# Start-up of the macaron block: constant and weight loads moved to the ACT queue, layer-norm and router scales merged into one power per part, first routing work re-interleaved

A Trainium2 kernel in raw Bass, reviewed for correctness before it was run.

## The reference

~~~python
import numpy as np
import jax
import jax.numpy as jnp
def _softmax(x, axis=-1):
    return jax.nn.softmax(x, axis=axis)
def _gelu(x):
    return jax.nn.gelu(x, approximate=True)
def _silu(x):
    return jax.nn.silu(x)
def _sigmoid(x):
    return jax.nn.sigmoid(x)
def _layernorm(x, axis=-1, eps=1e-05):
    m = jnp.mean(x, axis=axis, keepdims=True)
    v = jnp.var(x, axis=axis, keepdims=True)
    return (x - m) / jnp.sqrt(v + eps)
def _scatter_add(tgt, idx, src, axis=0):
    return tgt.at[idx].add(src)
def _segment_sum(src, seg, n):
    return jax.ops.segment_sum(src, seg, n)
kernel_name = 'mk_macaron_d1_jaxref_r8_ea3fe9'
def setup_inputs(seed: int=0):
    np.random.seed(seed)
    _w = jnp.asarray
    def _L0_attn_setup():
        import jax, jax.numpy as jnp
        import numpy as np
        import math
        WINDOW = 64
        N_HEAD = 16
        key = jax.random.key(seed)
        ks = jax.random.split(key, 5)
        B, L, D = (2, 512, 128)
        s = 0.02
        return {'x': jax.random.normal(ks[0], (B, L, D), dtype=jnp.float32), 'Wq': jax.random.normal(ks[1], (D, D), dtype=jnp.float32) * s, 'bq': jnp.zeros((D,), jnp.float32), 'Wk': jax.random.normal(ks[2], (D, D), dtype=jnp.float32) * s, 'bk': jnp.zeros((D,), jnp.float32), 'Wv': jax.random.normal(ks[3], (D, D), dtype=jnp.float32) * s, 'bv': jnp.zeros((D,), jnp.float32), 'Wo': jax.random.normal(ks[4], (D, D), dtype=jnp.float32) * s, 'bo': jnp.zeros((D,), jnp.float32)}
    _L0_attn_in = _L0_attn_setup()
    def _L0_ffn_setup():
        import jax, jax.numpy as jnp
        import numpy as np
        B, L, D = (2, 128, 128)
        HID, E, K = (256, 8, 2)
        key = jax.random.key(seed)
        ks = jax.random.split(key, 4)
        std = 0.02
        return {'x': jax.random.normal(ks[0], (B, L, D), dtype=jnp.float32), 'router_scale': jnp.ones((D,), dtype=jnp.float32), 'router_w': jax.random.normal(ks[1], (D, E), dtype=jnp.float32) * std, 'gating_w': jax.random.normal(ks[2], (E, 2, HID, D), dtype=jnp.float32) * std, 'linear_w': jax.random.normal(ks[3], (E, HID, D), dtype=jnp.float32) * std, 'per_expert_scale': jnp.ones((E,), dtype=jnp.float32)}
    _L0_ffn_in = _L0_ffn_setup()
    _d = {'L0_attn_x': _L0_attn_in['x'], 'L0_attn_Wq': _L0_attn_in['Wq'], 'L0_attn_bq': _L0_attn_in['bq'], 'L0_attn_Wk': _L0_attn_in['Wk'], 'L0_attn_bk': _L0_attn_in['bk'], 'L0_attn_Wv': _L0_attn_in['Wv'], 'L0_attn_bv': _L0_attn_in['bv'], 'L0_attn_Wo': _L0_attn_in['Wo'], 'L0_attn_bo': _L0_attn_in['bo'], 'L0_ffn_router_scale': _L0_ffn_in['router_scale'], 'L0_ffn_router_w': _L0_ffn_in['router_w'], 'L0_ffn_gating_w': _L0_ffn_in['gating_w'], 'L0_ffn_linear_w': _L0_ffn_in['linear_w'], 'L0_ffn_per_expert_scale': _L0_ffn_in['per_expert_scale']}
    _x0 = _d['L0_attn_x']
    _d['L0_attn_x'] = jax.random.normal(jax.random.fold_in(jax.random.key(seed), 1), (16, 256, 128), dtype=_x0.dtype)
    del _x0
    return _d
def reference(L0_attn_x, L0_attn_Wq, L0_attn_bq, L0_attn_Wk, L0_attn_bk, L0_attn_Wv, L0_attn_bv, L0_attn_Wo, L0_attn_bo, L0_ffn_router_scale, L0_ffn_router_w, L0_ffn_gating_w, L0_ffn_linear_w, L0_ffn_per_expert_scale):
    def _L0_attn_ref(x, Wq, bq, Wk, bk, Wv, bv, Wo, bo):
        import jax, jax.numpy as jnp
        import numpy as np
        import math
        WINDOW = 64
        N_HEAD = 16
        B, L, D = x.shape
        W, H = (WINDOW, N_HEAD)
        dh = D // H
        C = L // W
        scale = 1.0 / math.sqrt(dh)
        q = x @ Wq.T + bq
        k = x @ Wk.T + bk
        v = x @ Wv.T + bv
        kp = jnp.pad(k, ((0, 0), (W, 0), (0, 0)))
        vp = jnp.pad(v, ((0, 0), (W, 0), (0, 0)))
        idx = jnp.arange(C)[:, None] * W + jnp.arange(2 * W)[None, :]
        kc = kp[:, idx].reshape(B, C, 2 * W, H, dh)
        vc = vp[:, idx].reshape(B, C, 2 * W, H, dh)
        qc = q.reshape(B, C, W, H, dh)
        scores = jnp.einsum('bcqhd,bckhd->bchqk', qc, kc) * scale
        valid = idx >= W
        scores = jnp.where(valid[None, :, None, None, :], scores, jnp.float32(-1000000000.0))
        attn = jax.nn.softmax(scores, axis=-1)
        out = jnp.einsum('bchqk,bckhd->bcqhd', attn, vc).reshape(B, L, D)
        return out @ Wo.T + bo
    def _L0_ffn_ref(x, router_scale, router_w, gating_w, linear_w, per_expert_scale):
        import jax, jax.numpy as jnp
        import numpy as np
        B, L, D = (2, 128, 128)
        HID, E, K = (256, 8, 2)
        d = x.shape[-1]
        var = jnp.mean(jnp.square(x), axis=-1, keepdims=True)
        r_in = x * jax.lax.rsqrt(var + 1e-06)
        r_in = r_in * jax.lax.rsqrt(jnp.array(d, dtype=r_in.dtype)) * router_scale
        logits = jnp.dot(r_in, router_w).astype(jnp.float32)
        probs = jax.nn.softmax(logits, axis=-1)
        _, top_k_idx = jax.lax.top_k(logits, K)
        indicator = jax.nn.one_hot(top_k_idx, probs.shape[-1], dtype=probs.dtype)
        gate_weights = indicator.sum(axis=-2) * probs
        renorm = jnp.sum(gate_weights, axis=-1, keepdims=True)
        renorm = jnp.where(renorm > 0.0, renorm, 1.0)
        weights = probs / renorm
        top_k_w = jnp.take_along_axis(weights, top_k_idx, axis=-1)
        combine = jnp.einsum('blke,blk->ble', indicator, top_k_w)
        combine = combine * per_expert_scale
        gate0 = jnp.einsum('bld,ehd->bleh', x, gating_w[:, 0])
        gate1 = jnp.einsum('bld,ehd->bleh', x, gating_w[:, 1])
        act = jax.nn.gelu(gate0) * gate1
        out = jnp.einsum('bleh,ehd,ble->bld', act, linear_w, combine)
        return out.astype(x.dtype)
    x = L0_attn_x
    x = x + 0.5 * _L0_ffn_ref(_layernorm(x, axis=-1), L0_ffn_router_scale, L0_ffn_router_w, L0_ffn_gating_w, L0_ffn_linear_w, L0_ffn_per_expert_scale)
    x = x + _L0_attn_ref(_layernorm(x, axis=-1), L0_attn_Wq, L0_attn_bq, L0_attn_Wk, L0_attn_bk, L0_attn_Wv, L0_attn_bv, L0_attn_Wo, L0_attn_bo)
    x = x + 0.5 * _L0_ffn_ref(_layernorm(x, axis=-1), L0_ffn_router_scale, L0_ffn_router_w, L0_ffn_gating_w, L0_ffn_linear_w, L0_ffn_per_expert_scale)
    return x
_drawn_inputs = setup_inputs
def setup_inputs(seed=0):
    import zlib
    import numpy as np
    out = dict(_drawn_inputs(seed))
    spreads = {'L0_attn_bq': (0.0, 0.8),
     'L0_attn_bk': (0.0, 0.8),
     'L0_attn_bv': (0.0, 0.381),
     'L0_attn_bo': (0.0, 0.1),
     'L0_ffn_router_scale': (1.0, 0.6),
     'L0_ffn_per_expert_scale': (1.0, 0.6)}
    factors = {'L0_attn_Wq': 8.0,
     'L0_attn_Wk': 8.0,
     'L0_attn_Wv': 8.0,
     'L0_ffn_router_w': 8.0,
     'L0_ffn_gating_w': 8.0,
     'L0_ffn_linear_w': 8.0}
    for name, (base, spread) in spreads.items():
        noise = np.random.default_rng([zlib.crc32(name.encode()), seed]).standard_normal(out[name].shape)
        drawn = base * np.exp(spread * noise) if base else spread * noise
        out[name] = jnp.asarray(drawn.astype(out[name].dtype))
    for name, factor in factors.items():
        out[name] = (out[name] * factor).astype(out[name].dtype)
    return out
~~~

## The kernel before

This version passed the check below.

Parts that the change does not touch are left out, as marked.

~~~python
from contextlib import ExitStack
import concourse.bass as bass
from concourse import mybir
F32 = mybir.dt.float32
I32 = mybir.dt.int32
U32 = mybir.dt.uint32
ALU = mybir.AluOpType
ACT = mybir.ActivationFunctionType
AX_X = mybir.AxisListType.X
P = 128
NSEQ, L, D = 16, 256, 128
T = NSEQ * L // P
TG = 4
GROUPS = T // TG
H, DH, W = 16, 8, 64
C = L // W
TS = L // P
ROWS32 = 32
HG = P // ROWS32
HQ = H // HG
KINDS = 4
QRING = 6
KRING = 3
LEAD, TAIL = 8, 7
MASKED = -1e9
E, HID, TOPK = 8, 256, 2
GW = 2 * HID
EW = GW + 2 * D
REGION = NSEQ * L + P
RING = 4
XRING = 2 * RING
SLOTS = -(-((NSEQ * L * TOPK + E * (P - 1)) // P) // XRING) * XRING
SPARE = SLOTS - NSEQ * L * TOPK // P + 1
DENSE = 0
ORDER = (1, 0, 2, 3, 4, 5, 6, 7)
SENT = tuple(g for g in ORDER if g != DENSE)
PHASE_SLOTS = (-(-((len(SENT) * TG * P * TOPK + E * (P - 1)) // P) // XRING) * XRING, SLOTS)
FIRST = (0, PHASE_SLOTS[0])
WRITTEN = (2, 1)
SENDS = (16 * TG * TOPK * len(SENT), 16 * TG * TOPK * (len(SENT) + GROUPS))
ROWS = E * REGION + SPARE * P
FILLERS = E + SPARE
PARTS = 4
DIRECT = 2
BOUNDED = "computed on chip from counts that add up to the tokens"
SCALE = float(DH) ** -0.5
LN_EPS, RMS_EPS = 1e-5, 1e-6
# ... lines 48 to 50 left out
class Steps:
# ... lines 52 to 57 left out
    def later(self, ins):
        self.n += 1
        ins.then_inc(self.sem, 1)
    def wait(self):
        self.eng.wait_ge(self.sem, self.base + self.n)
    def enter(self, index, first, per):
# ... lines 64 to 68 left out
def macaron(nc, x, wq, bq, wk, bk, wv, bv, wo, bo, rscale, rw, experts, pes, consts, picks, out):
    xs = nc.dram_tensor("xs_rows", [ROWS, D + 1], F32, kind="Internal").ap()
    ys = nc.dram_tensor("ys_rows", [TOPK * NSEQ * L + FILLERS * P, D], F32, kind="Internal").ap()
# ... lines 72 to 74 left out
    with ExitStack() as ctx:
        def sb(name, shape, dt=F32):
            return ctx.enter_context(nc.sbuf_tensor(name, shape, dt))
        def sem(name):
            return ctx.enter_context(nc.semaphore(name))
        X = sb("X", [P, T, D])
        EXP = sb("EXP", [P, E * EW])
        WQ, WK, WV, WO = [sb(name, [P, D]) for name in ("WQ", "WK", "WV", "WO")]
        BQ, BK = sb("BQ", [P, 1]), sb("BK", [P, 1])
        BQS, TINY = sb("BQS", [P, 1]), sb("TINY", [P, 1])
        BV, BVB, BO = sb("BV", [P, 1]), sb("BVB", [P, P]), sb("BO", [P, D])
        RS, RW, RWS = sb("RS", [P, 1]), sb("RW", [P, E]), sb("RWS", [P, E])
        PES = sb("PES", [P, E])
        CN = sb("CN", [P, consts.shape[1]])
        o = 0
        parts = []
        for n in (P, P, P, HQ, E, E, E * (TG * GROUPS + 1), SLOTS * E, E * E, SLOTS, T, FILLERS):
            parts.append(CN[:, o:o + n])
            o += n
        IDN, BEFORE, ONES, HMASK, IOTA, REG0, KTH, SIOTA, TRI, SROW, TOKEN, FROW = parts
        PICKS = sb("PICKS", [P, picks.shape[1]])
        SEL = PICKS[:, 0:(KINDS + 2) * P].rearrange("p (v k) -> p v k", k=P)
        QS = sb("QS", [P, 2, L])
        QM = sb("QM", [P, QRING, 2, HQ, W])
        K = sb("K", [P, KRING, L])
        VM = sb("VM", [P, KRING, 3, H * ROWS32])
        MB = [sb(f"MB{i}", [P, P]) for i in range(2)]
        PT = [sb(f"PT{i}", [P, HG, KINDS * P]) for i in range(2)]
        MOP = [sb(f"MOP{i}", [P, 3, P]) for i in range(2)]
        PVS, RD, OS = sb("PVS", [P, HG, P]), sb("RD", [P, H]), sb("OS", [P, H, DH])
        CW = sb("CW", [P, T, TOPK])
        NHALF, REPS, EULER = sb("NHALF", [P, T]), sb("REPS", [P, T]), sb("EULER", [P, T])
        FILL = sb("FILL", [P, FILLERS, D + 1])
        ALL, LN, RT = [{m: sb(f"{m}_{which}", [P, n]) for m in ("mean", "var", "vareps", "rstd", "msq", "stok", "shift")}
                       for which, n in (("all", T), ("ln", TG), ("rt", TG))]
        BST, BSTR = sb("BST", [P, T // PARTS, 6]), sb("BSTR", [P, TG, 6])
        MSUM, MDIF, M2S = [sb(name, [P, T // PARTS]) for name in ("MSUM", "MDIF", "M2S")]
        XN = sb("XN", [P, TOPK, GROUPS, TG, D + 1])
        XNT = sb("XNT", [P, TG * P])
        LGS, TOP = sb("LGS", [P, TG, E]), sb("TOP", [P, TG, E])
        TIX = sb("TIX", [P, TG, E], U32)
        OH = sb("OH", [P, TOPK, T, E])
        IND = sb("IND", [P, TG, E])
        DL, EX, WZ = sb("DL", [P, T]), sb("EX", [P, T]), sb("WZ", [P, T])
        OHP, PK = sb("OHP", [P, TOPK, TG, E]), sb("PK", [P, TOPK * T])
        BT = sb("BT", [P, TG + 1, E])
        OHD = sb("OHD", [P, TOPK * T, E])
        IDX = sb("IDX", [P, GROUPS, TOPK, TG], U32)
        YG = sb("YG", [P, TOPK, TG, D])
        CNT, NT, END = sb("CNT", [P, E]), sb("NT", [P, E]), sb("END", [P, E])
        CMP = sb("CMP", [P, E * (TG * GROUPS + 1)])
        SLT = sb("SLT", [P, SLOTS * E])
        EID, ST0 = sb("EID", [P, SLOTS]), sb("ST0", [P, SLOTS])
        ROWI, WOFI, TAILI = sb("ROWI", [P, SLOTS], I32), sb("WOFI", [P, SLOTS], I32), sb("TAILI", [P, E], I32)
        XS = sb("XS", [P, XRING, D + 1])
        XST = [sb(f"XST{i}", [P, P]) for i in range(2)]
        GA = [sb(f"GA{i}", [P, HID]) for i in range(2)]
        AV = [sb(f"AV{i}", [P, HID]) for i in range(2)]
        WG = [sb(f"WG{i}", [P, GW]) for i in range(2)]
        YO = sb("YO", [P, XRING, D])
        DW, DA = sb("DW", [P, TG, E]), sb("DA", [P, TG, E])
        XA = sb("XA", [P, TG, D])
        XAT = sb("XAT", [P, L])
        PS = ctx.enter_context(nc.psum_tensor("PS", [P, 8, 512], F32))
        HPS = [PS[:, i, :] for i in range(2)]
        XTP = [PS[:, 2 + i, 0:P] for i in range(2)]
        YPS = [PS[:, 6 + i, 0:D] for i in range(2)]
        ABANK = [PS[:, i, :] for i in range(2)]
        BBANK = [PS[:, 2 + i, :] for i in range(HG)]
        M0, M1 = PS[:, 6, :], PS[:, 7, :]
        EARLY = PS[:, 4, :]
        ROUTER = [PS[:, 4, :], PS[:, 5, :], PS[:, 6, :]]
        XD = PT[1][:, 2, :]
        DG = [PT[0][:, 2 * i:2 * i + 2, :] for i in range(2)]
        DV = [PT[1][:, 0:2, :], QM[:, 0:2, :, :, :].rearrange("p r h a q -> p r (h a q)")]
        DY = PS[:, 7, :]
        x_loaded = [sem(f"x_loaded{h}") for h in range(PARTS)]
        w_loaded, e_loaded, xs_zeroed = sem("w_loaded"), sem("e_loaded"), sem("xs_zeroed")
        consts_set = sem("consts_set")
        pool_consts = sem("pool_consts")
        dve_step, act_step, pool_step = sem("dve_step"), sem("act_step"), sem("pool_step")
        var_ready, rstd_ready, stok_ready = sem("var_ready"), sem("rstd_ready"), sem("stok_ready")
        diff_ready, exp_ready = sem("diff_ready"), sem("exp_ready")
        xn_ready, rt_done, xnt_ready = sem("xn_ready"), sem("rt_done"), sem("xnt_ready")
        lg_done, ind_ready, px_done = sem("lg_done"), sem("ind_ready"), sem("px_done")
        lg_used, px_used = sem("lg_used"), sem("px_used")
        idx_ready = sem("idx_ready")
# ... lines 162 to 175 left out
        shift_ready = sem("shift_ready")
        bv_spread, bvo_done = sem("bv_spread"), sem("bvo_done")
        xa_ready, vx_done, xat_ready, v_ready = sem("xa_ready"), sem("vx_done"), sem("xat_ready"), sem("v_ready")
        vm_ready, vm_zeroed = [sem(f"vm_ready{i}") for i in range(KRING)], sem("vm_zeroed")
        qk_done, q_ready, k_ready, qm_ready = sem("qk_done"), sem("q_ready"), sem("k_ready"), sem("qm_ready")
        s23_done, r2_done, r3_done = sem("s23_done"), sem("r2_done"), sem("r3_done")
        m23_ready, m01_ready, mt_done, mt_ready = sem("m23_ready"), sem("m01_ready"), sem("mt_done"), sem("mt_ready")
        p01_ready, p23_ready, pv_done, pvs_ready = sem("p01_ready"), sem("p23_ready"), sem("pv_done"), sem("pvs_ready")
        to_done, os_ready, res_done = sem("to_done"), sem("os_ready"), sem("res_done")
        picks_loaded = sem("picks_loaded")
        totals_read = sem("totals_read")
        shifts_ready, dense_exp = sem("shifts_ready"), sem("dense_exp")
        dense_first, dense_second, dense_gelu = sem("dense_first"), sem("dense_second"), sem("dense_gelu")
        dense_gated, dense_down, dense_added = sem("dense_gated"), sem("dense_down"), sem("dense_added")
        stored, groups_sent, tiles_sent = sem("stored"), sem("groups_sent"), sem("tiles_sent")
        WEIGHT_LOADS = 12
        def tiles(g, n=TG):
            return bass.ds(g * TG, n)
        def group(i, ahead):
            g, r = divmod(i + ahead, TG)
            return g if r == 0 and 0 <= g < GROUPS else None
        def part_tiles(h):
            return slice(h * T // PARTS, (h + 1) * T // PARTS)
        def blk(t):
            return 0 <= t < T
        def seq(s):
            return 0 <= s < NSEQ
        def two_halves(bank, v):
            return bank[:, v * P:(v + 1) * P].rearrange("p (a q) -> p a q", q=W)
        def moved(i):
            return [n for n, t in enumerate((i, i - 3, i - 4)) if blk(t)]
        block = ctx.enter_context(nc.Block())
        @block.sync
        def _(sp):
            for h in range(PARTS):
                sp.dma_start(X[:, part_tiles(h), :], x_tiles[:, part_tiles(h), :]).then_inc(x_loaded[h], 16)
            for dst, src in ((CN, consts), (RS, rscale), (RW, rw), (PES, pes), (WQ, wq), (WK, wk), (WV, wv),
                             (BQ, bq), (BK, bk), (BV, bv), (BO, bo)):
                sp.dma_start(dst[:, :], src).then_inc(w_loaded, 16)
            sp.dma_start(WO[:, :], wo).then_inc(w_loaded, 16)
            sp.dma_start(PICKS[:, :], picks).then_inc(picks_loaded, 16)
            sp.dma_start(EXP[:, :], experts).then_inc(e_loaded, 16)
            sp.wait_ge(fill_ready, 1)
            sp.dma_start(xs[E * REGION:ROWS, :].rearrange("(n p) d -> p n d", p=P), FILL[:, E:, :]).then_inc(xs_zeroed, 16)
            def row_at(reg, entry, high):
                sp.load(reg, entry)
                return nc.s_assert_within(sp.snap(reg), min_val=0, max_val=high, skip_runtime_bounds_check_because=BOUNDED)
            row_regs = [sp.alloc_register(f"row{r}") for r in range(XRING)]
            def ffn(ph):
                sp.wait_ge(tails_ready, ph + 1)
                for e in range(E):
                    r = row_at(row_regs[e], TAILI[0:1, e:e + 1], ROWS - P)
                    sp.dma_start(xs[bass.ds(r, P), :], FILL[:, e, :]).then_inc(tails_zeroed, 16)
                sp.wait_ge(table_ready, ph + 1)
# ... lines 230 to 274 left out
        def _(pool):
# ... lines 276 to 282 left out
            pool.memset(VM[:, :, :, :].rearrange("p s w (h c) -> p (s w h) c", c=ROWS32)[:, :, DH:DH + 1], 1.0)\
                .then_inc(vm_zeroed, 1)
            def router_scales(st, at, done):
                rstd, msq, stok, n = st["rstd"][:, at], st["msq"][:, at], st["stok"][:, at], at.stop - at.start
                pool.tensor_tensor(rstd, st["vareps"][:, at], NHALF[:, 0:n], ALU.pow).then_inc(rstd_ready, 1)
                pool.wait_ge(rstd_ready, done + 1)
                step(pool.tensor_tensor(msq, rstd, rstd, ALU.mult))
                step(pool.tensor_tensor(msq, msq, st["var"][:, at], ALU.mult))
                step(pool.tensor_tensor(msq, msq, REPS[:, 0:n], ALU.add))
                pool.tensor_tensor(stok, msq, NHALF[:, 0:n], ALU.pow).then_inc(stok_ready, 1)
            def exponentials(ph):
                pool.wait_ge(diff_ready, GROUPS * (ph + 1))
                some = slice(0 if ph else TG, T)
                pool.tensor_tensor(EX[:, some], EULER[:, some], DL[:, some], ALU.pow).then_inc(exp_ready, 1)
            def dense_exponentials():
                pool.wait_ge(diff_ready, ORDER.index(DENSE) + 1)
                pool.tensor_tensor(EX[:, tiles(DENSE)], EULER[:, 0:TG], DL[:, tiles(DENSE)], ALU.pow).then_inc(dense_exp, 1)
            def start_route(k):
                pool.wait_ge(idx_ready, k + 1)
# ... lines 302 to 319 left out
                    if ph == 0 and s == 3:
                        attention_scales(DENSE)
                    if ph == 0 and s == 14:
                        mask_queries(0)
                with pool.Fori(WRITTEN[ph], PHASE_SLOTS[ph] // XRING) as i:
                    for r in range(XRING):
                        result(i, r)
            def part_scales(h):
                pool.wait_ge(var_ready, h + 1)
                router_scales(ALL, part_tiles(h), h)
            for h in range(PARTS):
                part_scales(h)
            def mask_queries(s):
                pool.wait_ge(q_ready, s + 1)
                for a in range(TS):
                    t = s * TS + a
                    need(pool, r2_done, t - QRING + 1)
                    for h in range(2):
                        q = QS[:, s % 2, a * P + h * W:a * P + (h + 1) * W]
                        ins = pool.tensor_tensor(QM[:, t % QRING, h, :, :], q.unsqueeze(1).broadcast_to([P, HQ, W]),
                                                 HMASK.unsqueeze(2).broadcast_to([P, HQ, W]), ALU.mult)
                    ins.then_inc(qm_ready, 1)
            def attention_scales(g):
                pool.wait_ge(lnvar_ready, g + 1)
                need(pool, xa_ready, g)
                step(pool.tensor_tensor(LN["rstd"][:, :], LN["vareps"][:, :], NHALF[:, 0:TG], ALU.pow))
                pool.tensor_tensor(LN["shift"][:, :], LN["mean"][:, :], LN["rstd"][:, :], ALU.mult)\
                    .then_inc(lnshift_ready, 1)
            def output_bias(g):
                pool.wait_ge(xa_ready, g + 1)
                pool.wait_ge(bo_ready, 1)
                pool.tensor_tensor(X[:, tiles(g), :], X[:, tiles(g), :],
                                   BO[:, :].unsqueeze(1).broadcast_to([P, TG, D]), ALU.add).then_inc(bo_added, 1)
            def scales_of(g):
                pool.wait_ge(var_ready, PARTS + g + 1)
                router_scales(RT, slice(0, TG), PARTS + g)
                pool.tensor_tensor(RT["shift"][:, :], RT["mean"][:, :], RT["rstd"][:, :], ALU.mult)\
# ... lines 357 to 371 left out
                    if part == 0:
                        start_route(len(SENT) + g)
                    send_tile(g, part)
                if group(i, -10) == GROUPS - 1:
                    route(len(SENT) + GROUPS - 1, GROUPS - 1)
            for k, g in enumerate(SENT):
                if k == 1:
                    dense_exponentials()
                route(k, g)
            exponentials(0)
            results(0)
            for i in range(T + TAIL):
                attend(i)
            exponentials(1)
            results(1)
        @block.tensor
        def _(pe):
            offsets = [pe.alloc_register(f"weight_offset{r}") for r in range(RING)]
            def transposes_of_router(k, place, bank):
# ... lines 391 to 395 left out
            def logits(k, bank, rows=XNT):
                need(pe, lg_used, k)
                pe.wait_ge(xnt_ready, k + 1)
                for i in range(TG):
                    ins = pe.matmul(bank[:, i * E:(i + 1) * E], rows[:, i * P:(i + 1) * P], RWS[:, :],
                                    start=True, stop=True)
                ins.then_inc(lg_done, 1)
            def prefixes(k, bank, last):
# ... lines 404 to 532 left out
            def stage(i, bank=M0):
# ... lines 534 to 546 left out
                elif seq(s):
                    pe.wait_ge(xat_ready, s + 1)
                    pe.matmul(bank[:, 0:L], WQ[:, :], XAT[:, :], start=True, stop=True)
                    pe.matmul(bank[:, L:2 * L], WK[:, :], XAT[:, :], start=True, stop=True).then_inc(qk_done, 1)
            def small_moves(i):
                for n in moved(i):
# ... lines 553 to 583 left out
            def values(t):
# ... lines 585 to 591 left out
                for b in range(HG):
                    p = PT[t % 2][:, b, :].rearrange("p (r h q) -> p r h q", r=2, q=W)
                    out = two_halves(M1, b)
                    for r in (None,) if a == 0 else (0, 1):
                        w = 0 if a == 0 else 2 if r == 0 else 1
                        for h in range(HQ):
# ... lines 598 to 601 left out
                            else:
                                ins = pe.matmul(out[strip(h), r, :], v, p[:, r, h, :], start=True, stop=True)
                ins.then_inc(pv_done, 1)
            def attend(i):
# ... lines 606 to 613 left out
                round_two(i)
                router_part(i)
                round_three(i)
                if moved(i):
                    pe.wait_ge(mt_ready, i + 1)
                stage(i)
                if blk(i - 2):
                    router_part_used(i)
                    to_tokens(i - 2)
            pe.wait_ge(w_loaded, 16 * WEIGHT_LOADS)
            pe.wait_ge(consts_set, 1)
            pe.wait_ge(bv_spread, 1)
            pe.matmul(M1[:, 0:D], BVB[:, :], WO[:, :], start=True, stop=True).then_inc(bvo_done, 1)
            rows_bank, logits_bank, prefixes_bank = ROUTER
            def dense_gates(e, second):
                if second:
                    need(pe, dense_gated, e)
                else:
                    need(pe, dense_gelu, e)
                for c in (2, 3) if second else (0, 1):
                    ins = pe.matmul(PS[:, c, :], EXP[:, e * EW + c * P:e * EW + (c + 1) * P], XD, start=True, stop=True)
                ins.then_inc(dense_second if second else dense_first, 1)
            def dense_products(e):
# ... lines 637 to 644 left out
            def dense_step(k):
                if 0 <= k - 2 < E:
                    dense_products(k - 2)
                if 0 <= k - 1 < E:
                    dense_gates(k - 1, False)
                    dense_gates(k - 1, True)
            def router_rows(k):
                transposes_of_router(k, ORDER[k], rows_bank)
                logits(k, logits_bank, XD if ORDER[k] == DENSE else XNT)
            router_rows(0)
            router_rows(1)
            for k, g in enumerate(ORDER):
                if g != DENSE:
                    prefixes(SENT.index(g), prefixes_bank, k == GROUPS - 1)
                if 1 < k + 1 < GROUPS and k > 0:
                    router_rows(k + 1)
                if k == 1:
                    pe.wait_ge(e_loaded, 16)
                    pe.wait_ge(bo_ready, 1)
                dense_step(k)
            for k in range(GROUPS, E + 2):
                dense_step(k)
            pe.wait_ge(px_used, len(SENT))
            ffn(0)
            pe.wait_ge(v_ready, 1)
            pe.wait_ge(xat_ready, 2)
            pe.wait_ge(yo_ready, PHASE_SLOTS[0])
            pe.wait_ge(picks_loaded, 16)
            for i in range(-1, T + TAIL):
                attend(i)
# ... lines 675 to 677 left out
        def _(act):
# ... lines 679 to 684 left out
            def ffn(ph):
# ... lines 686 to 694 left out
                def step(s, r):
                    if not (isinstance(s, int) and s == n - 1):
                        rows(s + 1, r + 1)
                    gelu(s, r)
                act.activation(TINY[:, :], BQ[:, :], ACT.Gelu_apprx_tanh).then_inc(act_step, 1)
                rows(0, 0)
                written = WRITTEN[ph] * XRING
# ... lines 702 to 717 left out
            def stage(i, bank=M0):
# ... lines 719 to 726 left out
                elif seq(s):
                    act.wait_ge(qk_done, s + 1)
                    need(act, qm_ready, TS * (s - 1))
                    act.activation(QS[:, s % 2, :], bank[:, 0:L], ACT.Identity, bias=BQS[:, :], scale=SCALE)\
                        .then_inc(q_ready, 1)
                    act.activation(K[:, s % KRING, :], bank[:, L:2 * L], ACT.Identity, bias=BK[:, :]).then_inc(k_ready, 1)
            def normalised(dst, t, st, a):
                return act.activation(dst, X[:, t, :], ACT.Identity, bias=st["shift"][:, a:a + 1], scale=st["rstd"][:, a:a + 1])
            def attention_rows(g, half=None):
# ... lines 736 to 745 left out
            def attend(i):
# ... lines 747 to 759 left out
                if blk(i - 2):
                    act.wait_ge(pv_done, i - 1)
                    act.copy(PVS[:, :, :].rearrange("p b q -> p (b q)"), M1).then_inc(pvs_ready, 1)
                if blk(i - 1):
                    act.wait_ge(r2_done, i)
                    probabilities(i - 1, 0).then_inc(p01_ready, 1)
                if (g := group(i, -8)) is not None:
                    router_rows(GROUPS + g, M1, XNT[:, :])
                if blk(i - 1):
                    act.wait_ge(r3_done, i + 2)
                    probabilities(i - 1, 1).then_inc(p23_ready, 1)
                stage(i)
            act.wait_ge(w_loaded, 16 * WEIGHT_LOADS)
            act.mul(BQS[:, :], BQ[:, :], SCALE).then_inc(act_step, 1)
            act.wait_ge(act_step, 1)
            def first_rows(k):
                g = ORDER[k]
                act.wait_ge(shifts_ready, g * PARTS // GROUPS + 1)
                for a in range(TG):
                    normalised(XN[:, 0, g, a, 0:D], g * TG + a, ALL, g * TG + a).then_inc(xn_ready, 1)
            def dense_gate(e):
                act.wait_ge(dense_first, e + 1)
# ... lines 782 to 796 left out
            act.wait_ge(act_step, 2)
            act.activation(TINY[:, :], BQ[:, :], ACT.Exp).then_inc(act_step, 1)
            act.wait_ge(act_step, 3)
            act.wait_ge(vm_zeroed, 2)
# ... lines 801 to 810 left out
        def _(dve):
            step = Steps(dve, dve_step)
            offsets = [dve.alloc_register(f"columns_offset{r}") for r in range(RING)]
            def row_stats(g, bst):
                for i in range(TG):
                    step.later(dve.bn_stats(bst[:, i, :], X[:, g * TG + i, :]))
            def moments(st, at, sign=1.0, bst=BST):
                n = at.stop - at.start
                m0, q0, m1, q1 = (bst[:, 0:n, i] for i in (1, 2, 4, 5))
                step.wait()
                step.later(dve.tensor_tensor(MSUM[:, 0:n], m0, m1, ALU.add))
                step.later(dve.tensor_tensor(MDIF[:, 0:n], m0, m1, ALU.subtract))
# ... lines 823 to 833 left out
            def rows_of(k, g, place, st, column):
                row_ids(g, place)
                for i in range(TG):
                    normalise(XN[:, 0, place, i, 0:D], g * TG + i, st, column(i)).then_inc(xn_ready, 1)
            def normalise(dst, t, st, a):
                return dve.tensor_scalar(dst, X[:, t, :], st["mean"][:, a], st["rstd"][:, a],
                                         ALU.subtract, ALU.mult)
            def scale_logits(k, stok, bank):
                dve.wait_ge(lg_done, k + 1)
                dve.tensor_tensor(LGS[:, :, :], bank[:, 0:TG * E].rearrange("p (t e) -> p t e", e=E),
                                  stok.unsqueeze(2).broadcast_to([P, TG, E]), ALU.mult).then_inc(lg_used, 1)
            def largest_two(g):
                for i in range(TG):
                    step.later(dve.max(TOP[:, i, :], LGS[:, i, :]))
                step.wait()
                for i in range(TG):
                    step.later(dve.max_index(TIX[:, i, :], TOP[:, i, :], LGS[:, i, :]))
            def one_hot(g, counted=True, last=False):
                step.wait()
                for c in range(TOPK):
                    step.later(dve.tensor_tensor(OH[:, c, tiles(g), :], IOTA.unsqueeze(1).broadcast_to([P, TG, E]),
                                                 TIX[:, :, c:c + 1].broadcast_to([P, TG, E]), ALU.is_equal))
                if counted:
                    step.wait()
                    step(dve.tensor_tensor(IND[:, :, :], OH[:, 0, tiles(g), :], OH[:, 1, tiles(g), :], ALU.add))
                    sums = TG if last else TG - 1
# ... lines 860 to 865 left out
            def rows_in_regions(k, g, place, bank, last):
# ... lines 867 to 872 left out
                ins.then_inc(px_used, 1)
                step.wait()
                dve.wait_ge(px_used, k + 1)
                dve.tensor_reduce(IDX[:, place, :, :], OHP[:, :, :, :], AX_X, ALU.max).then_inc(idx_ready, 1)
# ... lines 877 to 890 left out
            def table(ph):
                n = TG * GROUPS + 1
                step.wait()
                dve.tensor_copy(END[:, :], (M1 if ph else ROUTER[2])[:, TG * E:(TG + 1) * E]).then_inc(totals_read, 1)
                dve.wait_ge(totals_read, ph + 1)
                dve.tensor_copy(TAILI[:, :], END[:, :]).then_inc(tails_ready, 1)
# ... lines 897 to 922 left out
            def ffn(ph):
# ... lines 924 to 938 left out
                def ffn_round(i):
                    for r in range(XRING):
# ... lines 941 to 950 left out
                        if ph == 0 and fixed and s == 2:
                            moments(LN, slice(0, TG), -1.0).then_inc(lnvar_ready, 1)
                dve.wait_ge(table_ready, ph + 1)
                dve.wait_ge(e_loaded, 16)
# ... lines 955 to 965 left out
            def combine(g, c):
                dve.wait_ge(yg_in[c], 16 * g)
                step.wait()
                if c > 0:
                    dve.wait_ge(yg_used[0], g)
                for i in range(TG):
                    last = i == TG - 1
                    weighted_sum(g * TG + i, YG[:, c, i, :], c).then_inc(yg_used[c] if last else dve_step, 1)
                    step.n += not last
            def input_stats(g, half):
                if half == 0:
                    need(dve, lnshift_ready, g)
                else:
                    need(dve, yg_used[TOPK - 1], g)
                step.wait()
                for i in range(half * TG // 2, (half + 1) * TG // 2):
                    step.later(dve.bn_stats(BST[:, i, :], X[:, g * TG + i, :]))
# ... lines 983 to 985 left out
            def combine_last():
# ... lines 987 to 995 left out
                for g in range(GROUPS):
                    first_done = step.base + step.n
                    if g + 1 < GROUPS:
                        first_sums(g + 1)
                    dve.wait_ge(dve_step, first_done)
                    for i in range(TG):
                        weighted_sum(g * TG + i, XN[:, 1, g, i, 0:D], 1).then_inc(combined, 1)
# ... lines 1003 to 1011 left out
            def attend(i):
# ... lines 1013 to 1017 left out
                if i == 0:
# ... lines 1019 to 1021 left out
                    input_stats(1, 1)
                    moments(LN, slice(0, TG), -1.0).then_inc(lnvar_ready, 1)
                if i > 0 and (g := group(i, 8)) is not None:
                    combine(g, 0)
# ... lines 1026 to 1037 left out
                if (g := group(i, 7)) is not None:
                    input_stats(g, 1)
                    moments(LN, slice(0, TG), -1.0).then_inc(lnvar_ready, 1)
                if (g := group(i, -10)) is not None:
                    one_hot(g, last=g == GROUPS - 1)
                if blk(i - 4):
                    t = i - 4
                    dve.wait_ge(mt_ready, i + 1)
                    dve.wait_ge(bo_added, t // TG + 1)
                    dve.tensor_tensor(X[:, t, :], X[:, t, :], MOP[i % 2][:, 2, :], ALU.add).then_inc(res_done, 1)
                    if t % TG == 0:
                        need(dve, var_ready, PARTS + t // TG)
                    dve.wait_ge(res_done, t + 1)
                    step.later(dve.bn_stats(BSTR[:, t % TG, :], X[:, t, :]))
                if (g := group(i, -7)) is not None:
                    need(dve, shift_ready, g)
                    need(dve, xn_ready, TG * (GROUPS + g))
                    moments(RT, slice(0, TG), -1.0, BSTR).then_inc(var_ready, 1)
                if (g := group(i, -8)) is not None:
                    dve.wait_ge(scattered, SENDS[0])
                    row_ids(g, g)
                if (g := group(i, -9)) is not None:
                    dve.wait_ge(stok_ready, PARTS + g + 1)
                    scale_logits(GROUPS + g, RT["stok"][:, :], M1)
                if (g := group(i, -10)) is not None:
                    rows_in_regions(len(SENT) + g, g, g, M1, g == GROUPS - 1)
            for b in MB:
                step.later(dve.memset(b[:, :], 0.0))
            step.wait()
            for b in MB:
                step.later(dve.memset(b[:, :].rearrange("p (a c) -> p a c", c=ROWS32)[:, :, KINDS:KINDS + 1], 1.0))
            def part_stats(h):
                dve.wait_ge(x_loaded[h], 16)
                tiles_of_part = part_tiles(h)
                for i in range(T // PARTS):
                    step.later(dve.bn_stats(BST[:, i, :], X[:, tiles_of_part.start + i, :]))
                moments(ALL, tiles_of_part).then_inc(var_ready, 1)
            def first_rows(k):
                g = ORDER[k]
                dve.wait_ge(rstd_ready, g * PARTS // GROUPS + 1)
                for i in range(TG):
                    t = g * TG + i
                    normalise(XN[:, 0, g, i, 0:D], t, ALL, slice(t, t + 1)).then_inc(xn_ready, 1)
            def part_shifts(h):
                at = part_tiles(h)
                dve.wait_ge(rstd_ready, h + 1)
                dve.scalar_tensor_tensor(out=ALL["shift"][:, at], in0=ALL["mean"][:, at], scalar=-1.0, in1=ALL["rstd"][:, at],
                                         op0=ALU.mult, op1=ALU.mult).then_inc(shifts_ready, 1)
            def first_route(k):
                g = ORDER[k]
                if g != DENSE:
                    row_ids(g, g)
                dve.wait_ge(stok_ready, g * PARTS // GROUPS + 1)
                scale_logits(k, ALL["stok"][:, tiles(g)], ROUTER[1])
                dve.wait_ge(lg_used, k + 1)
                largest_two(g)
# ... lines 1094 to 1105 left out
            def dense_weights():
                dve.wait_ge(dense_exp, 1)
                at, n = tiles(DENSE), TG
                e = EX[:, at]
                step(dve.tensor_scalar(WZ[:, 0:n], e, 1.0, None, ALU.add))
                step(dve.reciprocal(WZ[:, 0:n], WZ[:, 0:n]))
                step(dve.tensor_tensor(DW[:, :, :], OH[:, 0, at, :], WZ[:, 0:n].unsqueeze(2).broadcast_to([P, n, E]), ALU.mult))
                step(dve.tensor_tensor(WZ[:, 0:n], WZ[:, 0:n], e, ALU.mult))
                step(dve.tensor_tensor(DA[:, :, :], OH[:, 1, at, :], WZ[:, 0:n].unsqueeze(2).broadcast_to([P, n, E]), ALU.mult))
                step(dve.tensor_tensor(DW[:, :, :], DW[:, :, :], DA[:, :, :], ALU.add))
                step(dve.scalar_tensor_tensor(out=DW[:, :, :], in0=DW[:, :, :], scalar=0.5,
                                              in1=PES[:, :].unsqueeze(1).broadcast_to([P, n, E]), op0=ALU.mult, op1=ALU.mult))
            def dense_gated_rows(e):
                dve.wait_ge(dense_second, e + 1)
                dve.wait_ge(dense_gelu, e + 1)
                dve.tensor_tensor(DV[e % 2], PS[:, 2:4, :], DG[e % 2], ALU.mult).then_inc(dense_gated, 1)
            def dense_sum(e):
                dve.wait_ge(dense_down, e + 1)
                need(dve, dense_added, TG * e)
                for i in range(TG):
                    t = DENSE * TG + i
                    dve.scalar_tensor_tensor(out=X[:, t, :], in0=DY[:, i * D:(i + 1) * D], scalar=DW[:, i, e:e + 1],
                                             in1=X[:, t, :], op0=ALU.mult, op1=ALU.add).then_inc(dense_added, 1)
            for h in range(PARTS - 1):
                part_stats(h)
            dve.wait_ge(w_loaded, 16 * WEIGHT_LOADS)
            dve.tensor_copy(BVB[:, :], BV[:, :].broadcast_to([P, P])).then_inc(bv_spread, 1)
            region_starts()
            dve.wait_ge(pool_consts, 1)
            dve.tensor_copy(FILL[:, :, D].bitcast(U32), FROW).then_inc(fill_ready, 1)
            dve.tensor_scalar(RWS[:, :], RW[:, :], RS[:, :], float(D) ** -0.5, ALU.mult, ALU.mult).then_inc(consts_set, 1)
            first_rows(0)
            first_rows(1)
            part_stats(PARTS - 1)
            for h in range(PARTS - 1):
                part_shifts(h)
            for k in range(GROUPS):
                first_route(k)
                if k == 0:
                    dve.wait_ge(bvo_done, 1)
                    dve.tensor_tensor(BO[:, :], BO[:, :], M1[:, 0:D], ALU.add).then_inc(bo_ready, 1)
                if k == 1:
                    part_shifts(PARTS - 1)
                dense_rows(k)
            table(0)
            for k in range(GROUPS, E + 2):
                dense_sums(k)
                dense_rows(k)
            ffn(0)
            dve.wait_ge(s23_done, 1)
            maxima(0, 2).then_inc(m23_ready, 1)
            weigh(0)
# ... lines 1158 to 1164 left out
def kernel(L0_attn_x, L0_attn_Wq, L0_attn_bq, L0_attn_Wk, L0_attn_bk, L0_attn_Wv, L0_attn_bv, L0_attn_Wo,
# ... lines 1166 to 1181 left out
    consts = np.concatenate([
        np.eye(P), part[:, None] < part[None, :], np.ones((P, P)), query_mask,
        np.tile(np.arange(E), (P, 1)), np.tile(np.arange(E) * REGION, (P, 1)),
        np.tile(np.arange(n_k) * P, (P, E)), np.tile(np.repeat(np.arange(SLOTS), E), (P, 1)),
        np.tile((np.arange(E)[None, :] <= np.arange(E)[:, None]).reshape(-1), (P, 1)),
        np.tile(np.arange(SLOTS), (P, 1)), part[:, None] + np.arange(T) * P,
# ... lines 1188 to 1199 left out
    aps = {n: nc.dram_tensor(n, a.shape, F32, kind="ExternalInput").ap() for n, a in arrays.items()}
    out = nc.dram_tensor("out", (NSEQ * L, D), F32, kind="ExternalOutput").ap()
# ... lines 1202 to 1205 left out
~~~

## The change

The change shortens the time before the first tokens are routed. The constants and weights load from the ACT queue, with a separate semaphore `c_loaded` for the three tensors the router needs, so DVE and PE can begin before all weights arrive. GpSimd takes both inverse square roots of a part in one `pow` over the stacked tensors `BOTH`, and DVE forms the router scale by two multiplications. Statistics for the later parts, and the output-bias product `BVB @ WO`, move into the routing loop, where they are meant to overlap other work.

~~~diff
--- before.py
+++ after.py
@@ -107,8 +107,10 @@
         FILL = sb("FILL", [P, FILLERS, D + 1])
         ALL, LN, RT = [{m: sb(f"{m}_{which}", [P, n]) for m in ("mean", "var", "vareps", "rstd", "msq", "stok", "shift")}
                        for which, n in (("all", T), ("ln", TG), ("rt", TG))]
         BST, BSTR = sb("BST", [P, T // PARTS, 6]), sb("BSTR", [P, TG, 6])
+        BOTH = [sb(f"BOTH{i}", [P, 2, T]) for i in range(2)]
+        ALL["vareps"], ALL["rstd"] = BOTH[0][:, 0, :], BOTH[1][:, 0, :]
         MSUM, MDIF, M2S = [sb(name, [P, T // PARTS]) for name in ("MSUM", "MDIF", "M2S")]
         XN = sb("XN", [P, TOPK, GROUPS, TG, D + 1])
         XNT = sb("XNT", [P, TG * P])
         LGS, TOP = sb("LGS", [P, TG, E]), sb("TOP", [P, TG, E])
@@ -148,8 +150,9 @@
         DG = [PT[0][:, 2 * i:2 * i + 2, :] for i in range(2)]
         DV = [PT[1][:, 0:2, :], QM[:, 0:2, :, :, :].rearrange("p r h a q -> p r (h a q)")]
         DY = PS[:, 7, :]
         x_loaded = [sem(f"x_loaded{h}") for h in range(PARTS)]
+        c_loaded = sem("c_loaded")
         w_loaded, e_loaded, xs_zeroed = sem("w_loaded"), sem("e_loaded"), sem("xs_zeroed")
         consts_set = sem("consts_set")
         pool_consts = sem("pool_consts")
         dve_step, act_step, pool_step = sem("dve_step"), sem("act_step"), sem("pool_step")
@@ -187,9 +190,9 @@
         shifts_ready, dense_exp = sem("shifts_ready"), sem("dense_exp")
         dense_first, dense_second, dense_gelu = sem("dense_first"), sem("dense_second"), sem("dense_gelu")
         dense_gated, dense_down, dense_added = sem("dense_gated"), sem("dense_down"), sem("dense_added")
         stored, groups_sent, tiles_sent = sem("stored"), sem("groups_sent"), sem("tiles_sent")
-        WEIGHT_LOADS = 12
+        WEIGHT_LOADS = 9
         def tiles(g, n=TG):
             return bass.ds(g * TG, n)
         def group(i, ahead):
             g, r = divmod(i + ahead, TG)
@@ -208,16 +211,12 @@
         @block.sync
         def _(sp):
             for h in range(PARTS):
                 sp.dma_start(X[:, part_tiles(h), :], x_tiles[:, part_tiles(h), :]).then_inc(x_loaded[h], 16)
-            for dst, src in ((CN, consts), (RS, rscale), (RW, rw), (PES, pes), (WQ, wq), (WK, wk), (WV, wv),
-                             (BQ, bq), (BK, bk), (BV, bv), (BO, bo)):
-                sp.dma_start(dst[:, :], src).then_inc(w_loaded, 16)
-            sp.dma_start(WO[:, :], wo).then_inc(w_loaded, 16)
-            sp.dma_start(PICKS[:, :], picks).then_inc(picks_loaded, 16)
             sp.dma_start(EXP[:, :], experts).then_inc(e_loaded, 16)
             sp.wait_ge(fill_ready, 1)
             sp.dma_start(xs[E * REGION:ROWS, :].rearrange("(n p) d -> p n d", p=P), FILL[:, E:, :]).then_inc(xs_zeroed, 16)
+            sp.dma_start(PICKS[:, :], picks).then_inc(picks_loaded, 16)
             def row_at(reg, entry, high):
                 sp.load(reg, entry)
                 return nc.s_assert_within(sp.snap(reg), min_val=0, max_val=high, skip_runtime_bounds_check_because=BOUNDED)
             row_regs = [sp.alloc_register(f"row{r}") for r in range(XRING)]
@@ -325,11 +324,13 @@
                     for r in range(XRING):
                         result(i, r)
             def part_scales(h):
                 pool.wait_ge(var_ready, h + 1)
-                router_scales(ALL, part_tiles(h), h)
-            for h in range(PARTS):
-                part_scales(h)
+                at, n = part_tiles(h), T // PARTS
+                pool.tensor_tensor(BOTH[1][:, :, at], BOTH[0][:, :, at], NHALF[:, 0:2 * n].rearrange("p (k t) -> p k t", k=2),
+                                   ALU.pow).then_inc(rstd_ready, 1)
+            part_scales(0)
+            part_scales(1)
             def mask_queries(s):
                 pool.wait_ge(q_ready, s + 1)
                 for a in range(TS):
                     t = s * TS + a
@@ -377,8 +378,10 @@
             for k, g in enumerate(SENT):
                 if k == 1:
                     dense_exponentials()
                 route(k, g)
+                if k < 2:
+                    part_scales(2 + k)
             exponentials(0)
             results(0)
             for i in range(T + TAIL):
                 attend(i)
@@ -619,12 +622,9 @@
                 stage(i)
                 if blk(i - 2):
                     router_part_used(i)
                     to_tokens(i - 2)
-            pe.wait_ge(w_loaded, 16 * WEIGHT_LOADS)
             pe.wait_ge(consts_set, 1)
-            pe.wait_ge(bv_spread, 1)
-            pe.matmul(M1[:, 0:D], BVB[:, :], WO[:, :], start=True, stop=True).then_inc(bvo_done, 1)
             rows_bank, logits_bank, prefixes_bank = ROUTER
             def dense_gates(e, second):
                 if second:
                     need(pe, dense_gated, e)
@@ -658,8 +658,11 @@
                     prefixes(SENT.index(g), prefixes_bank, k == GROUPS - 1)
                 if 1 < k + 1 < GROUPS and k > 0:
                     router_rows(k + 1)
                 if k == 1:
+                    pe.wait_ge(w_loaded, 16 * WEIGHT_LOADS)
+                    pe.wait_ge(bv_spread, 1)
+                    pe.matmul(M1[:, 0:D], BVB[:, :], WO[:, :], start=True, stop=True).then_inc(bvo_done, 1)
                     pe.wait_ge(e_loaded, 16)
                     pe.wait_ge(bo_ready, 1)
                 dense_step(k)
             for k in range(GROUPS, E + 2):
@@ -768,8 +771,13 @@
                 if blk(i - 1):
                     act.wait_ge(r3_done, i + 2)
                     probabilities(i - 1, 1).then_inc(p23_ready, 1)
                 stage(i)
+            for dst, src in ((CN, consts), (RS, rscale), (RW, rw)):
+                act.dma_start(dst[:, :], src).then_inc(c_loaded, 16)
+            for dst, src in ((PES, pes), (WQ, wq), (WK, wk), (WV, wv), (BQ, bq), (BK, bk), (BV, bv), (BO, bo)):
+                act.dma_start(dst[:, :], src).then_inc(w_loaded, 16)
+            act.dma_start(WO[:, :], wo).then_inc(w_loaded, 16)
             act.wait_ge(w_loaded, 16 * WEIGHT_LOADS)
             act.mul(BQS[:, :], BQ[:, :], SCALE).then_inc(act_step, 1)
             act.wait_ge(act_step, 1)
             def first_rows(k):
@@ -1065,14 +1073,23 @@
                 step.later(dve.memset(b[:, :], 0.0))
             step.wait()
             for b in MB:
                 step.later(dve.memset(b[:, :].rearrange("p (a c) -> p a c", c=ROWS32)[:, :, KINDS:KINDS + 1], 1.0))
+            def part_logit_scales(h):
+                at = part_tiles(h)
+                dve.wait_ge(rstd_ready, h + 1)
+                step(dve.tensor_tensor(ALL["stok"][:, at], ALL["vareps"][:, at], ALL["rstd"][:, at], ALU.mult))
+                dve.tensor_tensor(ALL["stok"][:, at], ALL["stok"][:, at], BOTH[1][:, 1, at], ALU.mult).then_inc(stok_ready, 1)
             def part_stats(h):
                 dve.wait_ge(x_loaded[h], 16)
                 tiles_of_part = part_tiles(h)
                 for i in range(T // PARTS):
                     step.later(dve.bn_stats(BST[:, i, :], X[:, tiles_of_part.start + i, :]))
-                moments(ALL, tiles_of_part).then_inc(var_ready, 1)
+                moments(ALL, tiles_of_part).then_inc(dve_step, 1)
+                step.n += 1
+                step.wait()
+                dve.scalar_tensor_tensor(out=BOTH[0][:, 1, tiles_of_part], in0=ALL["vareps"][:, tiles_of_part], scalar=RMS_EPS,
+                                         in1=ALL["var"][:, tiles_of_part], op0=ALU.mult, op1=ALU.add).then_inc(var_ready, 1)
             def first_rows(k):
                 g = ORDER[k]
                 dve.wait_ge(rstd_ready, g * PARTS // GROUPS + 1)
                 for i in range(TG):
@@ -1125,28 +1142,36 @@
                 for i in range(TG):
                     t = DENSE * TG + i
                     dve.scalar_tensor_tensor(out=X[:, t, :], in0=DY[:, i * D:(i + 1) * D], scalar=DW[:, i, e:e + 1],
                                              in1=X[:, t, :], op0=ALU.mult, op1=ALU.add).then_inc(dense_added, 1)
-            for h in range(PARTS - 1):
-                part_stats(h)
-            dve.wait_ge(w_loaded, 16 * WEIGHT_LOADS)
-            dve.tensor_copy(BVB[:, :], BV[:, :].broadcast_to([P, P])).then_inc(bv_spread, 1)
+            part_stats(0)
+            dve.wait_ge(c_loaded, 16 * 3)
             region_starts()
             dve.wait_ge(pool_consts, 1)
             dve.tensor_copy(FILL[:, :, D].bitcast(U32), FROW).then_inc(fill_ready, 1)
             dve.tensor_scalar(RWS[:, :], RW[:, :], RS[:, :], float(D) ** -0.5, ALU.mult, ALU.mult).then_inc(consts_set, 1)
+            part_stats(1)
             first_rows(0)
             first_rows(1)
-            part_stats(PARTS - 1)
-            for h in range(PARTS - 1):
-                part_shifts(h)
+            part_logit_scales(0)
+            part_shifts(0)
+            part_shifts(1)
             for k in range(GROUPS):
                 first_route(k)
                 if k == 0:
+                    part_logit_scales(1)
+                    part_stats(2)
+                    dve.wait_ge(w_loaded, 16 * WEIGHT_LOADS)
+                    dve.tensor_copy(BVB[:, :], BV[:, :].broadcast_to([P, P])).then_inc(bv_spread, 1)
                     dve.wait_ge(bvo_done, 1)
                     dve.tensor_tensor(BO[:, :], BO[:, :], M1[:, 0:D], ALU.add).then_inc(bo_ready, 1)
                 if k == 1:
-                    part_shifts(PARTS - 1)
+                    part_shifts(2)
+                    part_logit_scales(2)
+                    part_stats(3)
+                if k == 3:
+                    part_shifts(3)
+                    part_logit_scales(3)
                 dense_rows(k)
             table(0)
             for k in range(GROUPS, E + 2):
                 dense_sums(k)
~~~

## The check

The check is the build for the chip, then a run in the instruction-level simulator with its race detector on. The run must end, and the outputs must be finite and agree with the reference within bounds. The ways it can end:

A. it passes
B. a data race: two accesses to the same memory (SBUF, PSUM or DRAM) that nothing orders, a PSUM bank conflict among them
C. a semaphore race: a wait that different increments can meet, or an increment or clear that is not ordered with a wait and can change what the wait sees
D. deadlock or hang: instructions wait on each other for ever, whether the build finds the cycle, the simulator stops, or the run times out
E. NaN or inf turns up in an output or on the way
F. wrong values: finite, but they differ from the reference by more than the check allows
G. a read of memory that was never written or still holds another tile's data, or an access out of bounds
H. the build refuses the kernel: no space, an operand or instruction that the hardware rules do not allow, or a check of the builder such as low-precision accumulation
I. the chip stops the program with an error

## The review, before the run

**Loads.** `c_loaded` receives three DMAs and DVE waits `16 * 3`. `w_loaded` receives eight plus WO, which is nine, and `WEIGHT_LOADS = 9`. Every wait is for the full total, so partial DMA counts cannot satisfy it. PE reads CN (the identity) and RWS only after `consts_set`, which DVE raises after its own `c_loaded` wait. BV, BO, PES and WO stay behind `w_loaded` on DVE and PE. PICKS still has `picks_loaded`.

**Scales.** GpSimd reads `BOTH[0]` after `var_ready`, and DVE raises that on the instruction writing row 1. The `vareps` row is covered by `step.n += 1; step.wait()` before it. `NHALF[:, 0:2 * n]` is 16 of 32 columns, reshaped to match `[P, 2, 8]`.

Row 1 is `var + 1e-6*vareps`. Therefore `vareps * rstd * row1^-0.5` equals `rsqrt(var/vareps + 1e-6)`, as before. `BOTH` adds 512 bytes per partition.

**Part counts.**
- GpSimd runs parts 0 and 1 first. Part 2 follows `route(0, 1)`, and part 3 follows `route(1, 2)`.
- Part 2 needs `var_ready` 3, raised in DVE's k = 0 block. Part 3 needs 4, raised in the k = 1 block.
- `first_route(4)` needs `stok_ready` 3, raised in the k = 1 block. `first_route(6)` needs 4, raised in the k = 3 block.
- ACT's rows for groups 2 and 3 need `shifts_ready` 2, raised before the loop.
- After the four parts, GpSimd alone raises `stok_ready`, in later phases. Those sums hold.

**The moved bias product.** This is the place that deserves the least trust. DVE, in the k = 0 block and so before `first_route(1)`, executes `dve.wait_ge(bvo_done, 1)`. The old PE code issued that matmul before any routing. The new code issues it in PE's k = 1 iteration, after `router_rows(k + 1)`.

PE's order up to that point:
1. `router_rows(0)` and `router_rows(1)` run. `logits(1)` needs `lg_used` 1, which `first_route(0)` supplies.
2. At k = 0, `ORDER[0]` is 1, so `prefixes(0, ...)` runs. `dense_step(0)` is empty.
3. At k = 1, `ORDER[1]` is DENSE, so no prefixes run. The test `1 < 2 < 8 and k > 0` holds, so `router_rows(2)` runs.
4. `router_rows(2)` calls `logits(2, ...)`, whose first line is `need(pe, lg_used, k)`, a wait for `lg_used` of 2. The body of `need` is not shown, but every other use reads as "wait for at least n when n is positive".
5. Only then come the `bv_spread` wait and the matmul that raises `bvo_done`.

At this stage `lg_used` rises only in `scale_logits`, once per `first_route`. `first_route(0)` brings it to 1, and the second increment belongs to `first_route(1)`. DVE cannot reach `first_route(1)` until `bvo_done` is 1.

So DVE holds at `bvo_done` with `lg_used == 1`, and PE holds at `lg_used >= 2` with `bvo_done == 0`. Both engines run their streams in order and no other engine raises either semaphore. The cycle is closed for any timing.

The other waits before that point are satisfiable. The rows for k = 2 come from ACT, which has its shifts. `idx_ready` 1 lets GpSimd send group 1 and then do part 2. The weights arrive without depending on PE or DVE.

**PSUM.** The bias product writes bank 7 (`M1`). The routing banks are 4, 5 and 6, and the dense products into `DY` come after `bo_ready`. No bank conflict appears before the stall.

**Build.** The operands keep their dtypes and legal engines: GpSimd `tensor_tensor` on SBUF only, DMA from ACT into SBUF. Nothing there looks refusable.

Chances: A 2%, B 2%, C 1%, D 92%, E 0.5%, F 1%, G 0.5%, H 1%, I 0%.

Forecast: D

## The result

The version deadlocked.

~~~text
DeadlockException: Deadlock detected!
simulate(): machine quiescent with 8 timeline(s) still parked — deadlock:
  core 0 I-1701: parked on SemWait { wait: SyncWait { sync_type: semaphore, id: 124, ant_name: Some("lg_used"), wait_mode: sem_ge_imm, wait_value: Some(2), wait_reg: None }, receive_overhead_ns: 12 }
  core 0 I-61: parked on SemWait { wait: SyncWait { sync_type: semaphore, id: 128, ant_name: Some("tails_ready"), wait_mode: sem_ge_imm, wait_value: Some(1), wait_reg: None }, receive_overhead_ns: 0 }
  core 0 I-6914: parked on SemWait { wait: SyncWait { sync_type: semaphore, id: 210, ant_name: Some("dense_first"), wait_mode: sem_ge_imm, wait_value: Some(1), wait_reg: None }, receive_overhead_ns: 8 }
  core 0 I-6916: parked on DeviceAcquire { device: Engine { engine: Activation, component: WAIT_STAGE }, role: OTHER, parts: DeviceParts { mask: 65535, mode: 0 } }
  core 0 I-774: parked on SemWait { wait: SyncWait { sync_type: semaphore, id: 116, ant_name: Some("diff_ready"), wait_mode: sem_ge_imm, wait_value: Some(2), wait_reg: None }, receive_overhead_ns: 35 }
  core 0 I-777: parked on DeviceAcquire { device: Engine { engine: Pool, component: WAIT_STAGE }, role: OTHER, parts: DeviceParts { mask: 65535, mode: 0 } }
  core 0 I-7956: parked on SemWait { wait: SyncWait { sync_type: semaphore, id: 179, ant_name: Some("bvo_done"), wait_mode: sem_ge_imm, wait_value: Some(1), wait_reg: None }, receive_overhead_ns: 7 }
  core 0 I-7958: parked on DeviceAcquire { device: Engine { engine: DVE, component: WAIT_STAGE }, role: OTHER, parts: DeviceParts { mask: 65535, mode: 0 } }
  Core 0: PE waits for DVE, DVE waits for PE.
  The program has branches, so an instruction said to be still to come may never run.
  Core 0: PE is stuck at I-1701 (EventSemaphore, just before kernel.py:403): lg_used (Sem124) is 1 and must be >= 2. DVE I-7959 (TensorTensor, kernel.py:851) would add 1, but comes 2 instructions after I-7956, where DVE is stuck; 14 more instructions would add to it.
  Core 0: DVE is stuck at I-7956 (TensorTensor, kernel.py:1166): bvo_done (Sem179) is 0 and must be >= 1. PE I-1708 (Matmult, kernel.py:664) would add 1, but comes 6 instructions after I-1701, where PE is stuck.
  Core 0: ACT is stuck at I-6914 (Activation, kernel.py:791): dense_first (Sem210) is 0 and must be >= 1. PE I-1712 (Matmult, kernel.py:634) would add 1, but comes 9 instructions after I-1701, where PE is stuck; 7 more instructions would add to it.
[cut]
~~~

## The repair

A later version passed the same check. Against the failing version:

~~~diff
--- before.py
+++ after.py
@@ -650,24 +650,25 @@
                     dense_gates(k - 1, True)
             def router_rows(k):
                 transposes_of_router(k, ORDER[k], rows_bank)
                 logits(k, logits_bank, XD if ORDER[k] == DENSE else XNT)
             router_rows(0)
             router_rows(1)
             for k, g in enumerate(ORDER):
                 if g != DENSE:
                     prefixes(SENT.index(g), prefixes_bank, k == GROUPS - 1)
-                if 1 < k + 1 < GROUPS and k > 0:
-                    router_rows(k + 1)
                 if k == 1:
                     pe.wait_ge(w_loaded, 16 * WEIGHT_LOADS)
                     pe.wait_ge(bv_spread, 1)
                     pe.matmul(M1[:, 0:D], BVB[:, :], WO[:, :], start=True, stop=True).then_inc(bvo_done, 1)
+                if 1 < k + 1 < GROUPS and k > 0:
+                    router_rows(k + 1)
+                if k == 1:
                     pe.wait_ge(e_loaded, 16)
                     pe.wait_ge(bo_ready, 1)
                 dense_step(k)
             for k in range(GROUPS, E + 2):
                 dense_step(k)
             pe.wait_ge(px_used, len(SENT))
             ffn(0)
             pe.wait_ge(v_ready, 1)
             pe.wait_ge(xat_ready, 2)
@@ -1156,21 +1157,21 @@
             part_shifts(0)
             part_shifts(1)
             for k in range(GROUPS):
                 first_route(k)
                 if k == 0:
                     part_logit_scales(1)
                     part_stats(2)
                     dve.wait_ge(w_loaded, 16 * WEIGHT_LOADS)
                     dve.tensor_copy(BVB[:, :], BV[:, :].broadcast_to([P, P])).then_inc(bv_spread, 1)
+                if k == 1:
                     dve.wait_ge(bvo_done, 1)
                     dve.tensor_tensor(BO[:, :], BO[:, :], M1[:, 0:D], ALU.add).then_inc(bo_ready, 1)
-                if k == 1:
                     part_shifts(2)
                     part_logit_scales(2)
                     part_stats(3)
                 if k == 3:
                     part_shifts(3)
                     part_logit_scales(3)
                 dense_rows(k)
             table(0)
             for k in range(GROUPS, E + 2):
~~~

## Which parts matter

Each of these was run through the same check:

- only the part of the repair at lines 659 to 660 (from `if 1 < k + 1 < GROUPS and k > 0:`) of the failing version: deadlocked, as before
- only the part of the repair at lines 665 to 665 (from `pe.wait_ge(e_loaded, 16)`) of the failing version: deadlocked, as before
- only the part of the repair at lines 1165 to 1167 (from `dve.wait_ge(bvo_done, 1)`) of the failing version: passed the check

## Why

**The fault.** The output-bias product was moved to a late place on PE, while DVE still waits for it early. Each engine then stands in front of the instruction the other needs.

**DVE order.**
1. In trip k = 0, `first_route(0)` runs `scale_logits`, whose `.then_inc(lg_used, 1)` brings `lg_used` to 1.
2. Still in trip 0, DVE raises `bv_spread` and then reaches `dve.wait_ge(bvo_done, 1)`.
3. The second increment of `lg_used` is in `first_route(1)`, in trip k = 1, after that wait.

**PE order.**
1. `router_rows(0)` and `router_rows(1)` come before the loop. `logits(1)` needs `lg_used` 1, which it gets.
2. Trip k = 0 runs `prefixes` for group 1. `dense_step(0)` does nothing.
3. In trip k = 1 the group is `DENSE`, so no prefixes run. The test `1 < k + 1 < GROUPS and k > 0` holds and `router_rows(2)` is called.
4. Its `logits` starts with `need(pe, lg_used, k)` for k = 2.
5. The matmul with `.then_inc(bvo_done, 1)` comes only after that call.

So PE waits for an increment that DVE makes after its `bvo_done` wait, and DVE waits for an increment that PE makes after its `lg_used` wait. The tool prints both halves: "lg_used (Sem124) is 1 and must be >= 2" and "bvo_done (Sem179) is 0 and must be >= 1".

The counts agree. `GROUPS` is 8, so `scale_logits` runs 8 times in the first phase and 8 times in attention. One increment has been made, I-7959 is the next, and "14 more" makes 16. I-7959 is therefore the one in `first_route(1)`.

The other engines are held behind the pair:
- ACT waits at `dense_first` 1, which PE raises after its stop.
- GpSimd waits at `diff_ready` 2, the value `dense_exponentials` asks for. By that count it belongs to the second route on DVE; the line that raises it is not shown.
- Sync waits at `tails_ready` 1, raised in `table(0)` after the route loop.

The earlier version was safe because its PE issued the bias matmul before any `router_rows`, so `bvo_done` did not depend on routing.

**The repair.** The DVE part alone (lines 1165 to 1167) passed, so it decides. It puts `dve.wait_ge(bvo_done, 1)` and the `BO` addition under `if k == 1:`, after `first_route(1)`. DVE then raises `lg_used` to 2 before it waits, PE gets through `logits(2)`, and the matmul follows.

This is a cure: no wait is dropped. PE still waits for `bo_ready` before its first dense step that does anything, `dense_step(1)`. The `BO` addition therefore reads `M1` before dense products reach the same bank.

The PE edit was not needed. The runs of lines 659 to 660 and of line 665 each hold half of one move. The first takes the early `router_rows` call away. By reading, DVE would then lack the third `lg_done`. The second adds a later call but leaves the early one, so the same cycle stands. Both deadlocked, but their messages are not shown.

Those runs do not show what the whole PE move does alone. By reading it would also break the cycle, since the matmul would no longer stand behind `lg_used` 2; not run. Whether it improves timing is not shown either.

The merged scales, `c_loaded`, the ACT loads and `WEIGHT_LOADS = 9` stay untouched in the passing version and have no part in the fault.

## On a chip

A chip would hang too, and the execute would end in a timeout: the cycle follows from the code order of the two engines, not from timing. This rests on the code and on the Trainium skill's "Debugging Trainium Hangs", which names unsatisfiable semaphore waits as a cause of kernel hangs; no chip run is shown.

## The review in hindsight

The review was right, in letter and in cause. The deciding step was to write out PE's order up to the moved matmul and notice that "Only then come the `bv_spread` wait and the matmul that raises `bvo_done`", after a wait for `lg_used` of 2. It then counted `lg_used` on DVE and found that the second increment belongs to `first_route(1)`, beyond the `bvo_done` wait. The message shows the same two semaphores at the same values, 1 against 2 and 0 against 1.

It marked the body of `need` as not shown and inferred its meaning from other uses; the message bears that out with a wait value of 2. It also checked that the waits ahead of the stall could be met, and the run agrees: DVE and PE both got as far as the review placed them. The parts it called safe (load counts, the merged scales, part counts, banks) are unchanged in the version that passed.

## What to carry to other kernels

When a producer is moved later in one engine's stream, list every wait it now stands behind, and for each find whether the increment comes before or after the consumer's wait in the other engine's stream. Do the count at the first trips, where pipelined calls such as `router_rows(k + 1)` run ahead of the loop index. Moving the consumer's wait behind the increment that the producer's engine needs was enough here. Test such a repair with whole moves, since a version that only removes the call, or only adds it a second time, is a different program and says nothing about the move.
